# A change to a kernel

A Trainium2 kernel in Tile for eight cores. Each change is traced through the code before it is run; then its result is given, and at the end why.

## The inputs

From the reference program:

~~~python
kernel_name = 'mk_rec_standalone_d1_rec_r8_928428'
~~~

The reference program's inputs, by name, type and shape, before any split over the cores:

~~~text
r_strength: bfloat16 [512, 4, 4]
r_x: bfloat16 [512, 256]
L0_rec_er_W1: bfloat16 [256, 256]
L0_rec_er_b1: bfloat16 [256]
L0_rec_er_g1: bfloat16 [256]
L0_rec_er_be1: bfloat16 [256]
L0_rec_er_W2: bfloat16 [2048, 256]
L0_rec_er_b2: bfloat16 [2048]
L0_rec_ei_W1: bfloat16 [256, 256]
L0_rec_ei_b1: bfloat16 [256]
L0_rec_ei_g1: bfloat16 [256]
L0_rec_ei_be1: bfloat16 [256]
L0_rec_ei_W2: bfloat16 [2048, 256]
L0_rec_ei_b2: bfloat16 [2048]
L0_rec_Wq_r: bfloat16 [512, 512]
L0_rec_bq_r: bfloat16 [512]
L0_rec_Wq_i: bfloat16 [512, 512]
L0_rec_bq_i: bfloat16 [512]
L0_rec_Wk_r: bfloat16 [512, 512]
L0_rec_bk_r: bfloat16 [512]
L0_rec_Wk_i: bfloat16 [512, 512]
L0_rec_bk_i: bfloat16 [512]
L0_rec_Wv_r: bfloat16 [512, 512]
L0_rec_bv_r: bfloat16 [512]
L0_rec_Wv_i: bfloat16 [512, 512]
L0_rec_bv_i: bfloat16 [512]
L0_rec_Wo_r: bfloat16 [512, 512]
L0_rec_bo_r: bfloat16 [512]
L0_rec_Wo_i: bfloat16 [512, 512]
L0_rec_bo_i: bfloat16 [512]
L0_rec_int_Wr: bfloat16 [4, 512, 512]
L0_rec_int_Wi: bfloat16 [4, 512, 512]
L0_rec_meas_Mr: bfloat16 [512, 512]
L0_rec_meas_Mi: bfloat16 [512, 512]
L0_rec_post_W: bfloat16 [512, 512]
L0_rec_post_b: bfloat16 [512]
L0_rec_post_g: bfloat16 [512]
L0_rec_post_be: bfloat16 [512]
~~~

## The kernel

This version passes the check below.

~~~python
import numpy as np
import ml_dtypes
from concourse import mybir
AF = mybir.ActivationFunctionType
OP = mybir.AluOpType
AX = mybir.AxisListType
ET = mybir.EngineType
BF = mybir.dt.bfloat16
F32 = mybir.dt.float32
ALL = ("core_a", "core_b", "hbm")
P = "L0_rec_"
TINY = 2.0 ** -60
LNEXP = "natural_log_exp_and_others"
def input_shard_spec():
    return {"r_x": (ALL, None), "r_strength": (ALL, None, None)}
def _ap(t):
    return t[tuple(slice(None) for _ in t.shape)]
def _consts():
    c = np.zeros((128, 432), np.float32)
    p = np.arange(128)
    c[p, p] = 1.0
    for m in range(64):
        c[m + 64, 128 + m] = 1.0
        c[m, 128 + 64 + m] = -1.0
    c[p, 256 + p % 32] = 1.0
    c[p, 288 + p % 8] = 1.0
    c[p, 296 + p % 64] = 1.0
    c[p, 360 + p % 64] = -1.0
    c[:, 424:432] = np.where(p[:, None] % 8 == np.arange(8)[None], 0.0, -1e30)
    return c.astype(ml_dtypes.bfloat16)
def kernel(tc, ins, outs):
    with tc.manual_schedule(engines={ET.PE, ET.Activation, ET.DVE, ET.SP, ET.Pool}):
        _body(tc, ins, outs)
SEGS = ((0, 2, 256), (1, 4, 128), (3, 4, 128))
QS = ((0, 0, slice(0, 256, 2)), (0, 128, slice(256, 512, 2)), (1, 0, slice(1, 512, 4)), (2, 0, slice(3, 512, 4)))
def _body(tc, ins, outs):
    nc = tc.nc
    I = lambda n: _ap(ins[P + n])
    cdram = nc.inline_tensor(_consts(), "kconsts")
    with tc.sbuf_pool(name="w", bufs=1) as wp, tc.sbuf_pool(name="k", bufs=2) as kp, \
            tc.psum_pool(name="ps", bufs=8) as pp:
        def bank(dt=F32, n=512):
            return pp.tile([128, n], dt, name="bank", tag="bank")
        mm = nc.tensor.matmul
        V, A_, G = nc.vector, nc.scalar, nc.gpsimd
        rowt = wp.tile([1, 2, 256], BF, name="rowt")
        one1 = wp.tile([1, 64], BF, name="one1")
        V.memset(one1[:], 1.0)
        browA = wp.tile([128, 128], BF, name="browA")
        V.memset(browA[:], 0.0)
        zero = wp.tile([128, 512], BF, name="zero")
        V.memset(zero[:], 0.0)
        browB = wp.tile([128, 128], BF, name="browB")
        V.memset(browB[:], 0.0)
        cst = wp.tile([128, 432], BF, name="cst")
        ident = cst[:, 0:128]
        perm = cst[:, 128:256]
        msk = cst[:, 288:296]
        d64 = cst[:, 296:360]
        xn = wp.tile([64, 256], BF, name="xn")
        w1n = wp.tile([128, 2, 2, 256], BF, name="w1n")
        a128 = lambda n: I(n).rearrange("(a b) -> a b", b=128)
        a64 = lambda n: I(n).rearrange("(a b) -> a b", b=64)
        w2T = wp.tile([128, 2, 2, 2048], BF, name="w2T")
        w2n = wp.tile([128, 2, 16, 256], BF, name="w2n")
        G.dma_start(out=cst[:], in_=cdram[:, :])
        nc.sync.dma_start(out=xn[:], in_=_ap(ins["r_x"]))
        A_.dma_start(out=w1n[:, 0], in_=I("er_W1").rearrange("(c p) k -> p c k", p=128))
        nc.sync.dma_start(out=w1n[:, 1], in_=I("ei_W1").rearrange("(c p) k -> p c k", p=128))
        for r, t in enumerate(("er", "ei")):
            G.dma_start(out=rowt[:, r], in_=I(t + "_b1").unsqueeze(0))
        for r, t in enumerate(("er", "ei")):
            for g in range(4):
                nc.sync.dma_start(out=w2n[:, r, 4 * g:4 * g + 4],
                                  in_=I(t + "_W2")[512 * g:512 * g + 512].rearrange("(c p) k -> p c k", p=128))
        for r, t in enumerate(("er", "ei")):
            (A_ if r == 0 else G).dma_start(out=browA[2 * r:2 * r + 2, :], in_=a128(t + "_g1"))
            (A_ if r == 0 else G).dma_start(out=browA[4 + 2 * r:6 + 2 * r, :], in_=a128(t + "_be1"))
        for r, t in enumerate(("er", "ei")):
            (A_ if r == 0 else G).dma_start(out=browA[32 + 16 * r:48 + 16 * r, :], in_=a128(t + "_b2"))
        for o, nm in ((0, "bq"), (8, "bk")):
            for r, t in enumerate(("_r", "_i")):
                G.dma_start(out=browB[o:o + 8, 64 * r:64 * r + 64], in_=a64(nm + t))
        for r, t in enumerate(("_r", "_i")):
            G.dma_start(out=browB[16 + 4 * r:20 + 4 * r, :], in_=a128("bv" + t))
        A_.preload_act_table(AF.Gelu)
        st = wp.tile([128, 2, 4], BF, name="st")
        pbt = wp.tile([128, 3, 256], BF, name="pbt")
        BD = wp.tile([128, 8, 2, 128], BF, name="BD")
        def late_loads():
            for r, t in enumerate(("_r", "_i")):
                G.dma_start(out=browB[32 + 2 * r:34 + 2 * r, :], in_=a128("bq" + t)[0:2])
            for r, t in enumerate(("_r", "_i")):
                G.dma_start(out=browB[24 + 4 * r:28 + 4 * r, :], in_=a128("bo" + t))
            G.memset(BD[:], 0.0)
        def later_loads():
            for i in range(2):
                G.dma_start(out=st[64 * i:64 * i + 64],
                            in_=_ap(ins["r_strength"]).rearrange("b (s i) j -> i b s j", i=2)[i])
            for k, t in enumerate(("post_b", "post_g", "post_be")):
                for o in range(2):
                    G.dma_start(out=pbt[64 * o:64 * o + 64, k],
                                in_=I(t)[256 * o:256 * o + 256].unsqueeze(0).broadcast_to([64, 256]))
        wq = {}
        for nm in ("Wq", "Wk", "Wv", "Wo"):
            wq[nm] = wp.tile([128, 2, 4, 512], BF, name=nm)
            for r, t in enumerate(("_r", "_i")):
                nc.sync.dma_start_transpose(out=wq[nm][:, r], in_=I(nm + t))
        iw = []
        for s, (e0, es, w) in enumerate(SEGS):
            iw.append([wp.tile([128, 4, 4, w], BF, name=f"iw{s}{k}") for k in range(2)])
            for k, t in enumerate(("int_Wr", "int_Wi")):
                nc.sync.dma_start_transpose(out=iw[s][k][:].rearrange("p c n e -> p c (n e)"),
                                            in_=I(t).rearrange("n e k -> (n e) k")[e0::es])
        mw = wp.tile([128, 2, 4, 512], BF, name="mw")
        for r, t in enumerate(("meas_Mr", "meas_Mi")):
            nc.sync.dma_start_transpose(out=mw[:, r], in_=I(t))
        pw = wp.tile([128, 4, 512], BF, name="pw")
        nc.sync.dma_start_transpose(out=pw[:], in_=I("post_W"))
        onec = wp.tile([128, 1], BF, name="onec")
        V.memset(onec[:], 1.0)
        e8 = wp.tile([128, 1], F32, name="e8")
        V.memset(e8[:], 1e-8)
        l8 = wp.tile([128, 1], F32, name="l8")
        V.memset(l8[:], float(np.log(0.125)))
        nh = wp.tile([128, 1], F32, name="nh")
        V.memset(nh[:], -0.5)
        epsc = wp.tile([128, 2], F32, name="epsc")
        V.memset(epsc[:, 0:1], 0.0)
        V.memset(epsc[:, 1:2], 256 * 1e-5)
        tny = wp.tile([128, 1], F32, name="tny")
        V.memset(tny[:], TINY)
        def warm(n, w=512):
            wb = bank()
            for _ in range(n):
                mm(wb[:, 0:w], lhsT=zero[:, 0:128], rhs=zero[:, 0:w], start=True, stop=True)
        def rsqrt_pool(out, in_, eps, sgn=None):
            t = kp.tile([128, 1], F32, name="rsq")
            if sgn is None:
                V.tensor_scalar(t[:], in_, eps, None, OP.add)
            else:
                V.tensor_scalar(t[:], in_, sgn, eps, OP.mult, OP.add)
            G.tensor_tensor(out, t[:], nh[:], OP.pow)
        warm(6)
        tb = bank(BF, 1024)
        for c in range(2):
            nc.tensor.transpose(tb[:, 64 * c:64 * c + 64], xn[:, 128 * c:128 * c + 128], ident[0:64, 0:64])
        xT = wp.tile([128, 2, 64], BF, name="xT")
        V.tensor_copy(xT[:].rearrange("p a b -> p (a b)"), tb[:, 0:128])
        w1T = wp.tile([128, 2, 2, 256], BF, name="w1T")
        for r in range(2):
            tw = bank(BF, 1024)
            for k in range(2):
                for c in range(2):
                    nc.tensor.transpose(tw[:, 256 * k + 128 * c:256 * k + 128 * c + 128],
                                        w1n[:, r, c, 128 * k:128 * k + 128], ident)
            V.tensor_copy(w1T[:, r].rearrange("p a b -> p (a b)"), tw[:, 0:512])
        def w2t(r, g, eng):
            tw = bank(BF, 1024)
            for k in range(2):
                for c in range(4):
                    nc.tensor.transpose(tw[:, 512 * k + 128 * c:512 * k + 128 * c + 128],
                                        w2n[:, r, 4 * g + c, 128 * k:128 * k + 128], ident)
            if eng is None:
                A_.copy(w2T[:, r, 0, 512 * g:512 * g + 512], tw[:, 0:512])
                V.tensor_copy(w2T[:, r, 1, 512 * g:512 * g + 512], tw[:, 512:1024])
            else:
                eng(w2T[:, r, :, 512 * g:512 * g + 512], tw[:].rearrange("p (k m) -> p k m", k=2))
        hp = bank()
        for r in range(2):
            mm(hp[64 * r:64 * r + 64, 0:256], lhsT=one1[:], rhs=rowt[:, r], start=True, stop=False)
        for r in range(2):
            for k in range(2):
                mm(hp[64 * r:64 * r + 64, 0:256], lhsT=xT[:, k, :], rhs=w1T[:, r, k, :], start=False, stop=(k == 1))
        bs = kp.tile([128, 6], F32, name="bs")
        mv = kp.tile([128, 2], F32, name="mv")
        V.bn_stats(bs[:], hp[:, 0:256])
        V.bn_aggr(mv[:], bs[:])
        rst = kp.tile([128, 1], F32, name="rst")
        rsqrt_pool(rst[:], mv[:, 1:2], 1e-5)
        late_loads()
        w2t(0, 0, A_.copy)
        w2t(0, 1, V.tensor_copy)
        bps = bank(BF, 1024)
        nc.tensor.transpose(bps[:, 0:128], browA[:], ident)
        bcA = wp.tile([128, 64], F32, name="bcA")
        xh = wp.tile([128, 256], BF, name="xh")
        V.tensor_scalar(xh[:], hp[:, 0:256], mv[:, 0:1], rst[:], OP.subtract, OP.mult)
        V.tensor_copy(bcA[:], bps[:, 0:64])
        w2t(0, 2, A_.copy)
        w2t(0, 3, V.tensor_copy)
        tp = bank(BF, 1024)
        for c in range(2):
            nc.tensor.transpose(tp[:, 128 * c:128 * c + 128], xh[:, 128 * c:128 * c + 128], ident)
        hT = wp.tile([128, 2, 2, 64], BF, name="hT")
        for r in range(2):
            for c in range(2):
                A_.activation(hT[:, r, c, :], tp[:, 128 * c + 64 * r:128 * c + 64 * r + 64], AF.Gelu,
                              bias=bcA[:, 4 + 2 * r + c:5 + 2 * r + c], scale=bcA[:, 2 * r + c:2 * r + c + 1])
        sT = wp.tile([128, 2, 4, 256], BF, name="sT")
        def sproj(r):
            sps = [bank(), bank()]
            vec = (r,)
            for hb in range(2):
                for cc in range(2):
                    if hb not in vec:
                        a = 32 + 16 * r + 2 * hb + cc
                        sel = ident[:, a:a + 13:4].unsqueeze(1).unsqueeze(3).broadcast_to([128, 8, 4, 8])
                        mm(sps[hb][:, 256 * cc:256 * cc + 256], lhsT=browA[:], rhs=sel, start=(cc == 0), stop=False,
                           skip_group_check=True)
            for n, hb in ((0, 0), (0, 1), (1, 0), (1, 1), (2, 0), (2, 1), (3, 0), (3, 1)):
                for cc in range(2):
                    o = sps[hb][:, 256 * cc:256 * cc + 256].rearrange("p (g n b) -> p n g b", g=8, n=4)[:, n]
                    m0 = n * 512 + (2 * hb + cc) * 128
                    for k in range(2):
                        mm(o, lhsT=w2T[:, r, k, m0:m0 + 128], rhs=hT[:, r, k, :],
                           start=(hb in vec and k == 0 and n == 0 and cc == 0), stop=(k == 1), skip_group_check=True)
                if r == 0 and (n, hb) == (1, 1):
                    w2t(1, 2, V.tensor_copy)
                if n == 3:
                    dst = sT[:, r, 2 * hb:2 * hb + 2, :]
                    if hb in vec:
                        for cc in range(2):
                            a = 32 + 16 * r + 2 * hb + cc
                            V.tensor_tensor(dst[:, cc].rearrange("p (g n b) -> p g n b", g=8, n=4),
                                            sps[hb][:, 256 * cc:256 * cc + 256].rearrange(
                                                "p (g n b) -> p g n b", g=8, n=4),
                                            bcA[:, a:a + 13:4].unsqueeze(1).unsqueeze(3).broadcast_to([128, 8, 4, 8]),
                                            OP.add)
                    else:
                        A_.copy(dst.rearrange("p a b -> p (a b)"), sps[hb][:])
        w2t(1, 0, V.tensor_copy)
        w2t(1, 1, A_.copy)
        sproj(0)
        w2t(1, 3, V.tensor_copy)
        sproj(1)
        bpb = bank(BF, 1024)
        nc.tensor.transpose(bpb[:, 0:128], browB[:], ident)
        bcB = wp.tile([128, 36], F32, name="bcB")
        V.tensor_copy(bcB[:], bpb[:, 0:36])
        later_loads()
        S = wp.tile([128, 2, 2, 128], BF, name="S")
        G.tensor_tensor(S[:].rearrange("p a c (j b) -> p (a c j) b", b=64),
                        st[:].rearrange("p a j -> p (a j)").unsqueeze(2).broadcast_to([128, 8, 64]),
                        d64.unsqueeze(1).broadcast_to([128, 8, 64]), OP.mult)
        avg = wp.tile([128, 2, 64], F32, name="avg")
        G.tensor_scalar(avg[:], d64.unsqueeze(1).broadcast_to([128, 2, 64]), 1.0 / 512, None, OP.mult)
        qT = wp.tile([128, 8, 256], BF, name="qT")
        qP = wp.tile([128, 8, 256], BF, name="qP")
        kT = wp.tile([128, 8, 256], BF, name="kT")
        vv = wp.tile([128, 2, 2, 512], BF, name="vv")
        def proj(nm, dst, bo, hp_, eng):
            ps = bank()
            for q in range(2):
                h = 2 * hp_ + q
                for k in range(4):
                    for r in range(2):
                        mm(ps[64 * r:64 * r + 64, 256 * q:256 * q + 256], lhsT=wq[nm][:, r, k, 64 * h:64 * h + 64],
                           rhs=sT[:, r, k, :], start=(k == 0), stop=(k == 3))
            if eng == 0:
                for q in range(2):
                    h = 2 * hp_ + q
                    A_.activation(dst[:, h, :], ps[:, 256 * q:256 * q + 256], AF.Identity, bias=bcB[:, bo + h:bo + h + 1])
            else:
                V.tensor_tensor(dst[:, 2 * hp_:2 * hp_ + 2, :], ps[:].rearrange("p (a b) -> p a b", a=2),
                                bcB[:, bo + 2 * hp_:bo + 2 * hp_ + 2].unsqueeze(2).broadcast_to([128, 2, 256]), OP.add)
            return ps
        def qproj(hp_):
            ps = proj("Wq", qT, 0, hp_, 0)
            hs = slice(2 * hp_, 2 * hp_ + 2)
            v = ps[:].rearrange("p (a b) -> p a b", a=2)
            bias = bcB[:, hs].unsqueeze(2).broadcast_to([128, 2, 256])
            V.tensor_tensor(qP[0:64, hs, :], v[64:128], bias[64:128], OP.add)
            V.scalar_tensor_tensor(qP[64:128, hs, :], v[0:64], -1.0, bias[0:64], OP.mult, OP.subtract)
        def qpair(r):
            ps = bank()
            for p in range(2):
                for k in range(4):
                    mm(ps[:, 256 * p:256 * p + 256], lhsT=wq["Wq"][:, r, k, 128 * p:128 * p + 128], rhs=sT[:, r, k, :],
                       start=(p == 0 and k == 0), stop=(k == 3), skip_group_check=True)
            v = ps[:].rearrange("p (a b) -> p a b", a=2)
            b0 = 32 + 2 * r
            for o in range(2):
                sl = slice(64 * o, 64 * o + 64)
                hs = slice(o, 4, 2)
                bias = bcB[sl, b0:b0 + 2].unsqueeze(2).broadcast_to([64, 2, 256])
                for p in range(2):
                    A_.activation(qT[64 * r:64 * r + 64, 2 * p + o, :], ps[sl, 256 * p:256 * p + 256], AF.Identity,
                                  bias=bcB[sl, b0 + p:b0 + p + 1])
                if r == 1:
                    V.tensor_tensor(qP[0:64, hs, :], v[sl], bias, OP.add)
                else:
                    V.scalar_tensor_tensor(qP[64:128, hs, :], v[sl], -1.0, bias, OP.mult, OP.subtract)
        def scores(hc):
            sc = bank()
            mm(sc[:], lhsT=ident,
               rhs=cst[:, 424:432].unsqueeze(1).broadcast_to([128, 64, 8]), start=True, stop=False,
               skip_group_check=True)
            for a in range(2):
                lq = (qT, qP)[a]
                for hh in range(4):
                    h = 4 * hc + hh
                    for t in range(2):
                        c0 = 256 * a + 32 * (2 * hh + t)
                        for j in range(4):
                            g = 128 * t + 32 * j
                            mm(sc[32 * j:32 * j + 32, c0:c0 + 32],
                               lhsT=lq[:, h, g:g + 32], rhs=kT[:, h, g:g + 32], start=False, stop=True,
                               skip_group_check=True)
            return sc
        def softmax_ops(hc, sc):
            red = kp.tile([128, 64], F32, name="red")
            m2 = kp.tile([128, 32], F32, name="m2")
            mg = kp.tile([128, 8, 4], F32, name="mg")
            mx = kp.tile([128, 8], F32, name="mx")
            sm = kp.tile([128, 8], F32, name="sm")
            wt = kp.tile([128, 8, 4], BF, name="wt")
            we = kp.tile([128, 8, 32], BF, name="we")
            wT = kp.tile([128, 8, 32], BF, name="wT")
            def bd(j, eng):
                o = BD[32 * j:32 * j + 32, 4 * hc:4 * hc + 4, :, 32 * j:32 * j + 32].rearrange("p h t f -> p (h t) f")
                eng(o, wT[32 * j:32 * j + 32])
            return dict(
                red=lambda: V.tensor_reduce(red[:], sc[:].rearrange("p (g b) -> p g b", b=8), AX.X, OP.max),
                sq=lambda: V.tensor_tensor(red[:], red[:], red[:], OP.mult),
                m2=lambda: V.tensor_tensor(m2[:], red[:, 0:32], red[:, 32:64], OP.add),
                ln=lambda: A_.activation(m2[:], m2[:], AF.Ln, bias=e8[:]),
                mag=lambda: A_.activation(mg[:].rearrange("p a b -> p (a b)"), m2[:], AF.Exp, bias=l8[:], scale=0.5),
                mx=lambda: V.tensor_reduce(mx[:], mg[:], AX.X, OP.max),
                sub=lambda: V.tensor_tensor(mg[:], mg[:], mx[:].unsqueeze(2).broadcast_to([128, 8, 4]), OP.subtract),
                exp=lambda: A_.activation(mg[:], mg[:], AF.Exp),
                sum=lambda: V.tensor_reduce(sm[:], mg[:], AX.X, OP.add),
                rec=lambda: V.reciprocal(sm[:], sm[:]),
                wt=lambda: V.tensor_tensor(wt[:], mg[:], sm[:].unsqueeze(2).broadcast_to([128, 8, 4]), OP.mult),
                we=lambda: V.tensor_tensor(we[:].rearrange("p a (b c) -> p (a b) c", c=8),
                                           wt[:].rearrange("p a b -> p (a b)").unsqueeze(2).broadcast_to([128, 32, 8]),
                                           msk.unsqueeze(1).broadcast_to([128, 32, 8]), OP.mult),
                tr=lambda: V.transpose(wT[:].rearrange("p a b -> p (a b)"), we[:].rearrange("p a b -> p (a b)")),
                bd0=lambda: [bd(j, V.tensor_copy) for j in range(2)],
                bd1=lambda: [bd(j, V.tensor_copy) for j in range(2, 4)],
                bdx=lambda: [bd(j, e) for j, e in enumerate((V.tensor_copy, G.tensor_copy, V.tensor_copy, G.tensor_copy))],
                bdm=lambda: [bd(j, e) for j, e in enumerate((V.tensor_copy, V.tensor_copy, A_.copy, G.tensor_copy))],
            )
        def steps(ops, names):
            for n in names.split():
                ops[n]()
        def vproj(t, r, eng):
            ps = bank()
            for k in range(4):
                mm(ps[:], lhsT=sT[:, r, k, 128 * t:128 * t + 128], rhs=wq["Wv"][:, r, k, :], start=(k == 0), stop=(k == 3))
            (A_.copy if eng == 0 else V.tensor_copy)(vv[:, t, r, :], ps[:])
        oT = [wp.tile([128, 4, 256], BF, name=f"oT{r}") for r in range(2)]
        def attn_out(hc, r, obs):
            for cc in range(2):
                ob = obs[r, cc] = bank()
                for t in range(2):
                    for par in range(2):
                        h = 4 * hc + 2 * cc + par
                        mm(ob[64 * par:64 * par + 64, 128 * t:128 * t + 128],
                           lhsT=vv[:, t, r, 64 * h:64 * h + 64], rhs=BD[:, h, t, :], start=True, stop=True)
        def out_evac(hc, r, cc, ob, eng):
            b = bcB[:, 16 + 4 * r + 2 * hc + cc:17 + 4 * r + 2 * hc + cc]
            if eng == 0:
                A_.activation(oT[r][:, 2 * hc + cc, :], ob[:, 0:256], AF.Identity, bias=b)
            else:
                V.tensor_scalar(oT[r][:, 2 * hc + cc, :], ob[:, 0:256], b, None, OP.add)
        aT = [wp.tile([128, 4, 4, 2, 32], BF, name=f"aT{r}") for r in range(3)]
        wops = {}
        def wo(hc, r, ep):
            if hc == 0:
                wops[r, ep] = bank()
            ps = wops[r, ep]
            for e2 in range(2):
                ec = 2 * ep + e2
                o = ps[:, 256 * e2:256 * e2 + 256].rearrange("p (n g f) -> p g n f", n=4, g=8)
                for c in (2 * hc, 2 * hc + 1):
                    mm(o, lhsT=wq["Wo"][:, r, c, 128 * ec:128 * ec + 128], rhs=oT[r][:, c, :],
                       start=(c == 0 and e2 == 0), stop=(c == 3), skip_group_check=True)
            if hc == 1:
                b0 = 24 + 4 * r + 2 * ep
                dst = aT[r][:, 2 * ep:2 * ep + 2].rearrange("p e n t f -> p e (n t f)")
                if r == 1:
                    for e2 in range(2):
                        A_.activation(dst[:, e2], ps[:, 256 * e2:256 * e2 + 256], AF.Identity,
                                      bias=bcB[:, b0 + e2:b0 + e2 + 1])
                else:
                    V.tensor_tensor(dst, ps[:].rearrange("p (e f) -> p e f", e=2),
                                    bcB[:, b0:b0 + 2].unsqueeze(2).broadcast_to([128, 2, 256]), OP.add)
        def neg(ep):
            V.tensor_scalar(aT[2][:, 2 * ep:2 * ep + 2].rearrange("p e n t f -> p (e n t f)"),
                            aT[1][:, 2 * ep:2 * ep + 2].rearrange("p e n t f -> p (e n t f)"), -1.0, None, OP.mult)
        RI = [None] * 4
        def integ(q_, w):
            s, c0, _ = QS[q_]
            if RI[q_] is None:
                RI[q_] = bank()
            kq = [(k, q) for k in range(4) for q in range(2)]
            if q_ == 0:
                kq = [(k + 2 * g, q) for g in range(2) for q in (1, 0) for k in range(2)]
            for i, (k, q) in enumerate(kq):
                a = aT[((0, 2), (1, 0))[q][w]]
                for n in range(4):
                    h, f = 64 * (n % 2), 256 * q + 128 * (n // 2)
                    mm(RI[q_][h:h + 64, f:f + 128], lhsT=a[:, k, n].rearrange("p t f -> p (t f)"),
                       rhs=iw[s][w][:, k, n, c0:c0 + 128], start=(w == 0 and i == 0 and n < 2),
                       stop=(w == 1 and k == 3), skip_group_check=True)
        class Quarter:
            def __init__(self, i):
                self.i = i
                self.sq = wp.tile([128, 2, 256], BF, name=f"sqr{i}")
                self.rib = wp.tile([128, 2, 256], BF, name=f"rib{i}")
                self.m2 = wp.tile([128, 256], BF, name=f"mq{i}")
                self.lg = wp.tile([128, 256], F32, name=f"lg{i}")
                self.rv = wp.tile([128, 256], BF, name=f"rv{i}")
                self.z = wp.tile([128, 256], BF, name=f"z{i}")
                self.u = wp.tile([128, 2, 256], BF, name=f"u{i}")
                self.c = wp.tile([128, 2, 256], BF, name=f"c{i}")
            def sq3(self):
                A_.activation(self.sq[:].rearrange("p q f -> p (q f)"), RI[self.i][:], AF.Square)
                V.tensor_tensor(self.m2[:], self.sq[:, 0], self.sq[:, 1], OP.add)
                A_.copy(self.rib[:].rearrange("p q f -> p (q f)"), RI[self.i][:])
            def sqr(self, rib_act):
                A_.activation(self.sq[:].rearrange("p q f -> p (q f)"), RI[self.i][:], AF.Square)
                V.tensor_tensor(self.m2[:], self.sq[:, 0], self.sq[:, 1], OP.add)
                (A_.copy if rib_act else V.tensor_copy)(self.rib[:].rearrange("p q f -> p (q f)"), RI[self.i][:])
            def lnexp(self):
                G.tensor_scalar(self.z[:], self.m2[:], 0.0, None, OP.is_equal)
                A_.activation(self.lg[:], self.m2[:], AF.Ln, bias=tny[:])
                A_.activation(self.rv[:], self.lg[:], AF.Exp, scale=-0.5)
            def unit(self):
                V.tensor_tensor(self.u[:], self.rib[:], self.rv[:].unsqueeze(1).broadcast_to([128, 2, 256]), OP.mult)
            def mix_u(self):
                self.A = bank()
                av = self.A[:].rearrange("p (q d e) -> p q d e", q=2, d=2)
                for d in range(2):
                    for i in range(2):
                        mm(av[:, :, d], lhsT=S[:, i, d], rhs=self.u[:, :, 128 * i:128 * i + 128],
                           start=(d == 0 and i == 0), stop=(i == 1), skip_group_check=True)
            def mix_z(self, zsep=False):
                self.C = bank()
                for d in range(2):
                    for i in range(2):
                        mm(self.C[:, 128 * d:128 * d + 128], lhsT=S[:, i, d], rhs=self.z[:, 128 * i:128 * i + 128],
                           start=(d == 0 and i == 0), stop=(zsep and i == 1), skip_group_check=True)
            def vsum(self):
                V.tensor_tensor(self.rv[:], self.c[:, 0], self.c[:, 1], OP.add)
                V.tensor_tensor(self.rv[:], self.C[:, 0:256], self.rv[:], OP.add)
            def dots(self):
                V.tensor_tensor(self.c[:].rearrange("p q f -> p (q f)"), self.A[:],
                                self.u[:].rearrange("p q f -> p (q f)"), OP.mult)
            def mix_split(self):
                self.Ad = [bank(), bank()]
                self.Cd = [bank(), bank()]
                for d in range(2):
                    for i in range(2):
                        mm(self.Ad[d][:, 0:256].rearrange("p (q e) -> p q e", q=2), lhsT=S[:, i, d],
                           rhs=self.u[:, :, 128 * i:128 * i + 128], start=(i == 0), stop=(i == 1))
                for d in range(2):
                    for i in range(2):
                        mm(self.Cd[d][:, 0:128], lhsT=S[:, i, d], rhs=self.z[:, 128 * i:128 * i + 128],
                           start=(i == 0), stop=False, skip_group_check=True)
            def dots_split(self, d):
                f = slice(128 * d, 128 * d + 128)
                V.tensor_tensor(self.c[:, :, f], self.Ad[d][:, 0:256].rearrange("p (q e) -> p q e", q=2),
                                self.u[:, :, f], OP.mult)
            def dsum_split(self, d):
                f = slice(128 * d, 128 * d + 128)
                for q in range(2):
                    mm(self.Cd[d][:, 0:128], lhsT=ident, rhs=self.c[:, q, f], start=False, stop=(q == 1),
                       skip_group_check=True)
            def weigh_split(self, d):
                V.tensor_tensor(tq[:, d, :, QS[self.i][2]], self.rib[:, :, 128 * d:128 * d + 128],
                                self.Cd[d][:, 0:128].unsqueeze(1).broadcast_to([128, 2, 128]), OP.mult)
            def dsum(self):
                for q in range(2):
                    mm(self.C[:, 0:256], lhsT=ident, rhs=self.c[:, q], start=False, stop=(q == 1), skip_group_check=True)
            def ccopy(self):
                A_.copy(self.rv[:], self.C[:, 0:256])
            def weigh(self, eng, copied=False, qs=(0, 1)):
                out = tq[:, :, :, QS[self.i][2]].rearrange("p t q e -> p q t e")
                cv = (self.rv[:] if copied else self.C[:, 0:256]).rearrange("p (t e) -> p t e", t=2)
                for q in qs:
                    eng.tensor_tensor(out[:, q], self.rib[:, q].rearrange("p (t e) -> p t e", t=2), cv, OP.mult)
        tq = wp.tile([128, 2, 2, 512], BF, name="tq")
        def tail():
            sps = [bank(), bank()]
            s3 = wp.tile([128, 4, 3, 64], BF, name="s3")
            for cp in range(2):
                v = sps[cp][:, 0:256].rearrange("p (c k b) -> p c k b", c=2, k=2)
                for cc in range(2):
                    for q in range(2):
                        for i in range(2):
                            e = 128 * (2 * cp + cc)
                            mm(v[:, cc, q, :], lhsT=tq[:, i, q, e:e + 128], rhs=d64, start=(i == 0), stop=(i == 1))
                (V.tensor_copy if cp == 0 else A_.copy)(s3[:, 2 * cp:2 * cp + 2, 1:3], v)
            for cp in range(2):
                V.tensor_scalar(s3[:, 2 * cp:2 * cp + 2, 0], s3[:, 2 * cp:2 * cp + 2, 2], -1.0, None, OP.mult)
            warm(1)
            ssq = wp.tile([128, 4, 2, 64], BF, name="ssq")
            V.tensor_tensor(ssq[:], s3[:, :, 1:3], s3[:, :, 1:3], OP.mult)
            amp = wp.tile([128, 4, 64], BF, name="amp")
            po = bank()
            npb = bank()
            mps = [bank(), bank()]
            for op_ in range(2):
                mp = mps[op_]
                for w, k in ((0, 1), (1, 0)):
                    for d in range(4):
                        for o2 in range(2):
                            oc = 2 * op_ + o2
                            mm(mp[:, 128 * o2:128 * o2 + 128], lhsT=mw[:, w, d, 128 * oc:128 * oc + 128],
                               rhs=s3[:, d, k:k + 2].rearrange("p q b -> p (q b)"),
                               start=(w == 0 and d == 0 and o2 == 0), stop=(w == 1 and d == 3), skip_group_check=True)
            for d in range(4):
                for q in range(2):
                    for o in range(2):
                        mm(npb[64 * o:64 * o + 64, 0:1], lhsT=ssq[:, d, q, :], rhs=onec[:],
                           start=(d == 0 and q == 0), stop=(d == 3 and q == 1))
            msq = [kp.tile([128, 2, 2, 64], F32, name="msq") for _ in range(2)]
            ma = [kp.tile([128, 2, 64], F32, name="ma") for _ in range(2)]
            def msquare(op_):
                A_.activation(msq[op_][:].rearrange("p o q b -> p (o q b)"), mps[op_][:, 0:256], AF.Square)
                V.tensor_tensor(ma[op_][:], msq[op_][:, :, 0, :], msq[op_][:, :, 1, :], OP.add)
            def mroot(op_):
                A_.activation(amp[:, 2 * op_:2 * op_ + 2], ma[op_][:], AF.Exp, scale=0.5)
            msquare(0)
            A_.activation(ma[0][:], ma[0][:], AF.Ln, bias=tny[:])
            msquare(1)
            mroot(0)
            A_.activation(ma[1][:], ma[1][:], AF.Ln, bias=tny[:])
            mroot(1)
            A_.preload_act_table(AF.Gelu)
            rn = kp.tile([128, 1], F32, name="rn")
            rsqrt_pool(rn[:], npb[:, 0:1], 1e-8)
            ap_ = bank()
            am_ = bank()
            av_ = avg[:].rearrange("p a b -> p (a b)")
            mm(ap_[:, 1:2], lhsT=av_, rhs=epsc[:, 1:2], start=True, stop=False, skip_group_check=True)
            for k in range(4):
                for o in range(2):
                    mm(po[64 * o:64 * o + 64, 0:256], lhsT=amp[:, k, :], rhs=pw[:, k, 256 * o:256 * o + 256],
                       start=(k == 0), stop=(k == 3))
            warm(2)
            y = kp.tile([128, 256], F32, name="y")
            sums = kp.tile([128, 2], F32, name="sums")
            V.scalar_tensor_tensor(y[:], po[:, 0:256], rn[:], pbt[:, 0, :], OP.mult, OP.add, accum_out=sums[:, 0:1])
            y2 = kp.tile([128, 256], F32, name="y2")
            V.scalar_tensor_tensor(y2[:], y[:], 1.0, y[:], OP.mult, OP.mult, accum_out=sums[:, 1:2])
            mm(am_[:, 0:1], lhsT=av_, rhs=sums[:, 0:1], start=True, stop=True)
            me = kp.tile([128, 2], F32, name="me")
            V.tensor_scalar(me[:, 0:1], am_[:, 0:1], -1.0, None, OP.mult)
            V.tensor_scalar(me[:, 1:2], me[:, 0:1], me[:, 0:1], -1.0, OP.mult, OP.mult)
            mm(ap_[:, 1:2], lhsT=av_, rhs=sums[:, 1:2], start=False, stop=True, skip_group_check=True)
            nv = kp.tile([128, 1], F32, name="nv")
            V.tensor_scalar(nv[:], ap_[:, 1:2], me[:, 1:2], None, OP.add)
            rs2 = kp.tile([128, 1], F32, name="rs2")
            G.tensor_tensor(rs2[:], nv[:], nh[:], OP.pow)
            V.scalar_tensor_tensor(y[:], y[:], me[:, 0:1], pbt[:, 1, :], OP.add, OP.mult)
            V.scalar_tensor_tensor(y[:], y[:], rs2[:], pbt[:, 2, :], OP.mult, OP.add)
            return y
        qpair(0)
        qpair(1)
        for i in range(2, 4):
            qproj(i)
        proj("Wk", kT, 8, 0, 0)
        proj("Wk", kT, 8, 1, 0)
        A_.preload_act_table_set(LNEXP)
        proj("Wk", kT, 8, 2, 1)
        sc0 = scores(0)
        s0 = softmax_ops(0, sc0)
        steps(s0, "red sq m2 ln mag")
        proj("Wk", kT, 8, 3, 1)
        steps(s0, "mx sub exp")
        vproj(0, 1, 0)
        sc1 = scores(1)
        s1 = softmax_ops(1, sc1)
        steps(s0, "sum rec")
        steps(s1, "red")
        steps(s0, "wt")
        steps(s1, "sq")
        steps(s0, "we")
        steps(s1, "m2")
        steps(s0, "tr bdx")
        vproj(1, 1, 0)
        steps(s1, "ln mag")
        vproj(0, 0, 0)
        steps(s1, "mx sub exp")
        vproj(1, 0, 0)
        steps(s1, "sum rec wt we")
        ob0 = {}
        attn_out(0, 1, ob0)
        out_evac(0, 1, 0, ob0[1, 0], 0)
        out_evac(0, 1, 1, ob0[1, 1], 1)
        warm(1)
        attn_out(0, 0, ob0)
        steps(s1, "tr bdm")
        wo(0, 1, 0)
        out_evac(0, 0, 0, ob0[0, 0], 0)
        wo(0, 1, 1)
        out_evac(0, 0, 1, ob0[0, 1], 1)
        ob1 = {}
        for r in (1, 0):
            attn_out(1, r, ob1)
            for cc in range(2):
                out_evac(1, r, cc, ob1[r, cc], cc)
        wo(0, 0, 0)
        wo(0, 0, 1)
        wo(1, 1, 0)
        wo(1, 0, 0)
        wo(1, 1, 1)
        wo(1, 0, 1)
        neg(0)
        neg(1)
        Q = [Quarter(i) for i in range(4)]
        integ(0, 0)
        integ(0, 1)
        Q[0].sqr(False)
        Q[0].lnexp()
        Q[0].unit()
        integ(1, 0)
        integ(1, 1)
        Q[1].sqr(False)
        Q[1].lnexp()
        integ(2, 0)
        Q[1].unit()
        integ(2, 1)
        Q[0].mix_u()
        Q[0].mix_z(True)
        Q[0].dots()
        Q[2].sqr(True)
        Q[2].lnexp()
        Q[0].vsum()
        Q[0].weigh(G, True)
        integ(3, 0)
        integ(3, 1)
        Q[2].unit()
        Q[1].mix_u()
        Q[2].mix_u()
        Q[1].mix_z()
        Q[2].mix_z()
        Q[3].sq3()
        Q[1].dots()
        Q[3].lnexp()
        Q[2].dots()
        warm(1, 128)
        Q[1].dsum()
        Q[1].ccopy()
        Q[1].weigh(G, True)
        Q[2].dsum()
        Q[2].ccopy()
        Q[3].unit()
        Q[3].mix_split()
        Q[2].weigh(V, qs=(0,))
        Q[2].weigh(G, True, qs=(1,))
        Q[3].dots_split(0)
        Q[3].dots_split(1)
        warm(1, 128)
        Q[3].dsum_split(0)
        Q[3].dsum_split(1)
        warm(2)
        Q[3].weigh_split(0)
        Q[3].weigh_split(1)
        yo = wp.tile([128, 256], BF, name="yo")
        every = wp.tile([128, 8, 256], BF, name="every")
        ov = _ap(outs[0]).rearrange("(r b) (o f) -> o b r f", r=8, o=2)
        parts = [slice(0, 24), slice(24, 64), slice(64, 104), slice(104, 128)]
        with tc.collective(replica_groups=[list(range(8))], shared_outs=[every[p] for p in parts], sems=len(parts)) as cc:
            y = tail()
            A_.activation(yo[:], y[:], AF.Gelu)
            for i, p in enumerate(parts):
                cc.remote_dma_broadcast_einops(every[p], yo[p], remote_sem=cc.sems[i], repeat="R p f -> S p R f")
            for i, p in enumerate(parts):
                cc.wait_inc(cc.sems[i], 16, acquire=[every[p]])
        for i, p in enumerate(parts):
            (nc.sync if i % 2 == 0 else A_).dma_start(out=ov[p.start // 64, p.start % 64:p.start % 64 + p.stop - p.start],
                                                      in_=every[p])
~~~

## The check

Each version is built for the chip and then run in the instruction-level simulator with its race detector on. The run must end, and the outputs must be finite and agree with the reference within bounds. A version can fail by a data race, a semaphore race, a deadlock, NaN or inf, wrong values, a read of memory that it has not written, or a refusal by the build. The simulator fills memory that was never written with NaN and refuses most reads of bytes that still belong to an earlier tile. Tile gives a tile its slot at its first write; tiles of one tag take their slots in the order in which the code first writes them, while other ready work may be reordered; a deadlock over slots is found when the kernel is built.

## Change 1, to the kernel above

~~~diff
--- before.py
+++ after.py
@@ -89,7 +89,8 @@
         BD = wp.tile([128, 8, 2, 128], BF, name="BD")
         def late_loads():
             for r, t in enumerate(("_r", "_i")):
-                G.dma_start(out=browB[32 + 2 * r:34 + 2 * r, :], in_=a128("bq" + t)[0:2])
+                for o, nm in ((32, "bq"), (36, "bk")):
+                    G.dma_start(out=browB[o + 2 * r:o + 2 * r + 2, :], in_=a128(nm + t)[0:2])
             for r, t in enumerate(("_r", "_i")):
                 G.dma_start(out=browB[24 + 4 * r:28 + 4 * r, :], in_=a128("bo" + t))
             G.memset(BD[:], 0.0)
@@ -125,9 +126,6 @@
         V.memset(l8[:], float(np.log(0.125)))
         nh = wp.tile([128, 1], F32, name="nh")
         V.memset(nh[:], -0.5)
-        epsc = wp.tile([128, 2], F32, name="epsc")
-        V.memset(epsc[:, 0:1], 0.0)
-        V.memset(epsc[:, 1:2], 256 * 1e-5)
         tny = wp.tile([128, 1], F32, name="tny")
         V.memset(tny[:], TINY)
         def warm(n, w=512):
@@ -236,9 +234,8 @@
         sproj(1)
         bpb = bank(BF, 1024)
         nc.tensor.transpose(bpb[:, 0:128], browB[:], ident)
-        bcB = wp.tile([128, 36], F32, name="bcB")
-        V.tensor_copy(bcB[:], bpb[:, 0:36])
-        later_loads()
+        bcB = wp.tile([128, 40], F32, name="bcB")
+        V.tensor_copy(bcB[:], bpb[:, 0:40])
         S = wp.tile([128, 2, 2, 128], BF, name="S")
         G.tensor_tensor(S[:].rearrange("p a c (j b) -> p (a c j) b", b=64),
                         st[:].rearrange("p a j -> p (a j)").unsqueeze(2).broadcast_to([128, 8, 64]),
@@ -265,32 +262,25 @@
                 V.tensor_tensor(dst[:, 2 * hp_:2 * hp_ + 2, :], ps[:].rearrange("p (a b) -> p a b", a=2),
                                 bcB[:, bo + 2 * hp_:bo + 2 * hp_ + 2].unsqueeze(2).broadcast_to([128, 2, 256]), OP.add)
             return ps
-        def qproj(hp_):
-            ps = proj("Wq", qT, 0, hp_, 0)
-            hs = slice(2 * hp_, 2 * hp_ + 2)
-            v = ps[:].rearrange("p (a b) -> p a b", a=2)
-            bias = bcB[:, hs].unsqueeze(2).broadcast_to([128, 2, 256])
-            V.tensor_tensor(qP[0:64, hs, :], v[64:128], bias[64:128], OP.add)
-            V.scalar_tensor_tensor(qP[64:128, hs, :], v[0:64], -1.0, bias[0:64], OP.mult, OP.subtract)
-        def qpair(r):
+        def qturn(hs):
+            V.tensor_copy(qP[0:64, hs, :], qT[64:128, hs, :])
+            V.tensor_scalar(qP[64:128, hs, :], qT[0:64, hs, :], -1.0, None, OP.mult)
+        def pair(nm, dst, r, b0, engs):
             ps = bank()
             for p in range(2):
                 for k in range(4):
-                    mm(ps[:, 256 * p:256 * p + 256], lhsT=wq["Wq"][:, r, k, 128 * p:128 * p + 128], rhs=sT[:, r, k, :],
+                    mm(ps[:, 256 * p:256 * p + 256], lhsT=wq[nm][:, r, k, 128 * p:128 * p + 128], rhs=sT[:, r, k, :],
                        start=(p == 0 and k == 0), stop=(k == 3), skip_group_check=True)
-            v = ps[:].rearrange("p (a b) -> p a b", a=2)
-            b0 = 32 + 2 * r
+            b0 += 2 * r
             for o in range(2):
                 sl = slice(64 * o, 64 * o + 64)
-                hs = slice(o, 4, 2)
-                bias = bcB[sl, b0:b0 + 2].unsqueeze(2).broadcast_to([64, 2, 256])
-                for p in range(2):
-                    A_.activation(qT[64 * r:64 * r + 64, 2 * p + o, :], ps[sl, 256 * p:256 * p + 256], AF.Identity,
-                                  bias=bcB[sl, b0 + p:b0 + p + 1])
-                if r == 1:
-                    V.tensor_tensor(qP[0:64, hs, :], v[sl], bias, OP.add)
+                if engs[o] == 0:
+                    for p in range(2):
+                        A_.activation(dst[64 * r:64 * r + 64, 2 * p + o, :], ps[sl, 256 * p:256 * p + 256], AF.Identity,
+                                      bias=bcB[sl, b0 + p:b0 + p + 1])
                 else:
-                    V.scalar_tensor_tensor(qP[64:128, hs, :], v[sl], -1.0, bias, OP.mult, OP.subtract)
+                    V.tensor_tensor(dst[64 * r:64 * r + 64, o:4:2, :], ps[sl].rearrange("p (a b) -> p a b", a=2),
+                                    bcB[sl, b0:b0 + 2].unsqueeze(2).broadcast_to([64, 2, 256]), OP.add)
         def scores(hc):
             sc = bank()
             mm(sc[:], lhsT=ident,
@@ -532,10 +522,8 @@
             A_.preload_act_table(AF.Gelu)
             rn = kp.tile([128, 1], F32, name="rn")
             rsqrt_pool(rn[:], npb[:, 0:1], 1e-8)
-            ap_ = bank()
             am_ = bank()
             av_ = avg[:].rearrange("p a b -> p (a b)")
-            mm(ap_[:, 1:2], lhsT=av_, rhs=epsc[:, 1:2], start=True, stop=False, skip_group_check=True)
             for k in range(4):
                 for o in range(2):
                     mm(po[64 * o:64 * o + 64, 0:256], lhsT=amp[:, k, :], rhs=pw[:, k, 256 * o:256 * o + 256],
@@ -545,25 +533,31 @@
             sums = kp.tile([128, 2], F32, name="sums")
             V.scalar_tensor_tensor(y[:], po[:, 0:256], rn[:], pbt[:, 0, :], OP.mult, OP.add, accum_out=sums[:, 0:1])
             y2 = kp.tile([128, 256], F32, name="y2")
-            V.scalar_tensor_tensor(y2[:], y[:], 1.0, y[:], OP.mult, OP.mult, accum_out=sums[:, 1:2])
+            V.scalar_tensor_tensor(y2[:], y[:], 1.0 / 512, y[:], OP.mult, OP.mult, accum_out=sums[:, 1:2])
             mm(am_[:, 0:1], lhsT=av_, rhs=sums[:, 0:1], start=True, stop=True)
-            me = kp.tile([128, 2], F32, name="me")
-            V.tensor_scalar(me[:, 0:1], am_[:, 0:1], -1.0, None, OP.mult)
-            V.tensor_scalar(me[:, 1:2], me[:, 0:1], me[:, 0:1], -1.0, OP.mult, OP.mult)
-            mm(ap_[:, 1:2], lhsT=av_, rhs=sums[:, 1:2], start=False, stop=True, skip_group_check=True)
+            m2 = kp.tile([128, 1], F32, name="m2")
+            A_.activation(m2[:], am_[:, 0:1], AF.Square)
+            me = kp.tile([128, 1], F32, name="me")
+            A_.mul(me[:], am_[:, 0:1], -1.0)
+            oth = kp.tile([128, 1], F32, name="oth")
+            for o in range(2):
+                V.tensor_scalar(oth[64 * o:64 * o + 64], sums[64 - 64 * o:128 - 64 * o, 1:2], 1e-5, None, OP.add)
             nv = kp.tile([128, 1], F32, name="nv")
-            V.tensor_scalar(nv[:], ap_[:, 1:2], me[:, 1:2], None, OP.add)
+            V.scalar_tensor_tensor(nv[:], oth[:], sums[:, 1:2], m2[:], OP.add, OP.subtract)
             rs2 = kp.tile([128, 1], F32, name="rs2")
             G.tensor_tensor(rs2[:], nv[:], nh[:], OP.pow)
-            V.scalar_tensor_tensor(y[:], y[:], me[:, 0:1], pbt[:, 1, :], OP.add, OP.mult)
+            V.scalar_tensor_tensor(y[:], y[:], me[:], pbt[:, 1, :], OP.add, OP.mult)
             V.scalar_tensor_tensor(y[:], y[:], rs2[:], pbt[:, 2, :], OP.mult, OP.add)
             return y
-        qpair(0)
-        qpair(1)
-        for i in range(2, 4):
-            qproj(i)
-        proj("Wk", kT, 8, 0, 0)
-        proj("Wk", kT, 8, 1, 0)
+        pair("Wq", qT, 0, 32, (0, 0))
+        later_loads()
+        pair("Wq", qT, 1, 32, (0, 1))
+        qturn(slice(0, 4))
+        proj("Wq", qT, 0, 2, 0)
+        proj("Wq", qT, 0, 3, 1)
+        qturn(slice(4, 8))
+        pair("Wk", kT, 0, 36, (0, 1))
+        pair("Wk", kT, 1, 36, (0, 1))
         A_.preload_act_table_set(LNEXP)
         proj("Wk", kT, 8, 2, 1)
         sc0 = scores(0)
@@ -577,23 +571,21 @@
         steps(s0, "sum rec")
         steps(s1, "red")
         steps(s0, "wt")
-        steps(s1, "sq")
-        steps(s0, "we")
-        steps(s1, "m2")
-        steps(s0, "tr bdx")
+        steps(s1, "sq m2")
+        steps(s0, "we tr bdx")
         vproj(1, 1, 0)
         steps(s1, "ln mag")
         vproj(0, 0, 0)
         steps(s1, "mx sub exp")
         vproj(1, 0, 0)
-        steps(s1, "sum rec wt we")
+        steps(s1, "sum rec wt")
         ob0 = {}
         attn_out(0, 1, ob0)
         out_evac(0, 1, 0, ob0[1, 0], 0)
         out_evac(0, 1, 1, ob0[1, 1], 1)
         warm(1)
         attn_out(0, 0, ob0)
-        steps(s1, "tr bdm")
+        steps(s1, "we tr bdm")
         wo(0, 1, 0)
         out_evac(0, 0, 0, ob0[0, 0], 0)
         wo(0, 1, 1)
@@ -650,10 +642,10 @@
         Q[2].ccopy()
         Q[3].unit()
         Q[3].mix_split()
-        Q[2].weigh(V, qs=(0,))
         Q[2].weigh(G, True, qs=(1,))
         Q[3].dots_split(0)
         Q[3].dots_split(1)
+        Q[2].weigh(V, qs=(0,))
         warm(1, 128)
         Q[3].dsum_split(0)
         Q[3].dsum_split(1)
@@ -663,7 +655,7 @@
         yo = wp.tile([128, 256], BF, name="yo")
         every = wp.tile([128, 8, 256], BF, name="every")
         ov = _ap(outs[0]).rearrange("(r b) (o f) -> o b r f", r=8, o=2)
-        parts = [slice(0, 24), slice(24, 64), slice(64, 104), slice(104, 128)]
+        parts = [slice(32 * i, 32 * i + 32) for i in range(4)]
         with tc.collective(replica_groups=[list(range(8))], shared_outs=[every[p] for p in parts], sems=len(parts)) as cc:
             y = tail()
             A_.activation(yo[:], y[:], AF.Gelu)
~~~

### Trace

1. The diff, hunk by hunk.
- `late_loads`: adds DMAs of the first two `bk` rows into `browB[36 + 2r : 38 + 2r]`, for r = 0, 1.
- Constants: `epsc` and its two memsets go.
- `bcB` grows from 36 to 40 columns, and the `later_loads()` call after it goes.
- `qproj` and `qpair` become `qturn` and a general `pair`, which touch `qT`, `qP`, `kT`, one bank per `pair`.
- `tail`: `ap_` and its two matmuls go; new `m2`, `me` [128,1], `oth`; `y2` is scaled by 1/512.
- Call sequence: `pair`/`qturn` calls, with `later_loads()` after the first `pair`; K heads 0-3 use `pair`.
- Softmax steps reordered; `Q[2].weigh(V, ...)` moved later.
- `parts` becomes four slices of 32 partitions.

2. The bias rows. For r = 0 the new lines write `browB[32:34]` (bq) and `browB[36:38]` (bk); for r = 1, `browB[34:36]` and `browB[38:40]`. The other rows in use are 0:8 and 8:16 (bq and bk by 64), 16:24 (bv), 24:32 (bo), so nothing overlaps. `late_loads()` is called before `nc.tensor.transpose(bpb[:, 0:128], browB[:], ident)`, and `V.tensor_copy(bcB[:], bpb[:, 0:40])` then holds the four new columns 36 to 39. `V.memset(browB[:], 0.0)` comes earlier. Closed by the 40-column copy.

3. Who uses `epsc`? Its only reader is the `mm(ap_[:, 1:2], ...)` with `rhs=epsc[:, 1:2]`, and that line is removed in the same change. No name dangles.

4. Moved load. `later_loads` is the only function that writes `st` and `pbt`:
`G.dma_start(out=st[64 * i:64 * i + 64], in_=...)` for i = 0, 1. Question: which lines read `st`, and are they still behind the call? The reader is
`G.tensor_tensor(S[:]..., st[:].rearrange("p a j -> p (a j)").unsqueeze(2).broadcast_to([128, 8, 64]), d64..., OP.mult)`.
This line stands at body level, directly after `V.tensor_copy(bcB[:], bpb[:, 0:40])`. It is not inside a function, so it executes as the body is walked.

5. The order in which the body is walked is now: transposes, `sproj(0)`, `sproj(1)`, `bcB` copy, `S` from `st`, `avg`, then only definitions up to `tail`, then `pair("Wq", qT, 0, 32, (0, 0))`, then `later_loads()`. The sole write of `st` therefore follows its sole read. Is there an earlier write? The allocation `st = wp.tile([128, 2, 4], BF, name="st")` is no write, no memset names `st`, and `late_loads`, which does run earlier, touches `browB` and `BD` only. Nothing closes the suspicion.

6. Could the dependency tracking turn the read around? Dependencies are taken from the access history in the order the code writes the instructions. A read followed by a later write gives an order in which the write stays behind the read; it never makes the read stay behind the write. Both are also issued by Pool, with the read first. Moreover, a tile takes its slot at its first write, so at the read of `st` there is no slot yet that belongs to it. All 128 partitions × 8 values are read unwritten. Whether this is met at build or at the read in simulation, it is a read of memory that nobody has written. If it were allowed through, `S` would be NaN and feed `mix_u` and `mix_z`.

7. `pbt`, the other target, is read only in `tail`, long after the new call site. That half of the move is sound.

8. `pair` for Wq, r = 0: p = 0 multiplies weight columns 0:128, i.e. heads 0 and 1; partitions 64·o of the bank hold head 2p + o. The activation writes `qT[0:64, 2p + o]` with `bcB[sl, 32 + p]`; row 32 + p of `browB` is `a128("bq_r")[p]`, whose entry 64·o + d is head 2p + o, so the bias fits. With engs value 1 the destination `o:4:2` selects heads o and o + 2, matching the two column halves. One PSUM input and one SBUF input, the latter with a matching start partition: legal. For Wk the base is 36 + 2r, columns 36 to 39, in range.

9. `qturn(slice(0, 4))`: qP low half takes the imaginary half of `qT`, high half takes minus the real half; the old code gave −v − bias, the same. Heads 0-3 are written by both `pair` calls before it, heads 4-7 by the two `proj` calls before the second `qturn`. Values agree apart from rounding.

10. The tail. `sums[:, 1:2]` now holds the sum of squares over one 256-wide half, divided by 512. `oth` takes the other half plus 1e-5: o = 0 reads partitions 64:128 into 0:64, o = 1 the reverse. Then `nv = oth + sums − m2`, where `m2` is the square of the mean out of `am_`, since `av_` holds 1/512 where p and column agree modulo 64. The result is variance plus 1e-5, as before. In `nv`, both tensor inputs start at partition 0. The `m2` name shares the tag of the [128,32] softmax tiles; a slot is sized to the largest, and those tiles are finished by then.

11. Remaining moves. `steps(s1, "sq m2")` before `we` of s0 uses separate tiles. `we` of s1 moves behind `attn_out(0, 0, ob0)`, still before its `tr`. `Q[2].weigh(V, qs=(0,))` still reads `C` of quarter 2 after `dsum`. `parts` covers 0 to 128 in 32s; start // 64 gives 0, 0, 1, 1, and no slice crosses 64.

12. Weighing. The only fault found is certain on every schedule: `S` is built from `st` before any instruction writes it. It is met far ahead of any output, so the forecast is a refused read of unwritten memory. NaN reaching the outputs is the lesser alternative, should the read itself go unremarked.

Verdict before the run: it reads memory that it has not written, or goes out of bounds (chance of passing: 3 in 100).

### Result

The version read memory that it had not written, or went out of bounds.

~~~text
concourse.bass_interp.WorkerFailure: Worker process crashed during simulation: 1 (exit code 1), 2 (exit code 1), 3 (exit code 1), 4 (exit code 1), 5 (exit code 1), 6 (exit code 1), 7 (exit code 1), 8 (exit code 1)
Worker 1 raised RuntimeError: Attempt to read data for sbuf tensor st_146 (id: 16) accessed memory that's uninitialized
(The other workers' errors are in this exception's `raised`, and on stderr.)
~~~

## Trying a fix

Steps 4 to 6 found it: `st_146` in the message is the tile `st`, read while building `S` before `later_loads()` fills it, and all eight workers raise it. The product moves behind the relocated call, because restoring the early call would undo the postponed loads.

~~~diff
--- before.py
+++ after.py
@@ -238,7 +238,4 @@
         V.tensor_copy(bcB[:], bpb[:, 0:40])
         S = wp.tile([128, 2, 2, 128], BF, name="S")
-        G.tensor_tensor(S[:].rearrange("p a c (j b) -> p (a c j) b", b=64),
-                        st[:].rearrange("p a j -> p (a j)").unsqueeze(2).broadcast_to([128, 8, 64]),
-                        d64.unsqueeze(1).broadcast_to([128, 8, 64]), OP.mult)
         avg = wp.tile([128, 2, 64], F32, name="avg")
         G.tensor_scalar(avg[:], d64.unsqueeze(1).broadcast_to([128, 2, 64]), 1.0 / 512, None, OP.mult)
@@ -552,4 +549,7 @@
         pair("Wq", qT, 0, 32, (0, 0))
         later_loads()
+        G.tensor_tensor(S[:].rearrange("p a c (j b) -> p (a c j) b", b=64),
+                        st[:].rearrange("p a j -> p (a j)").unsqueeze(2).broadcast_to([128, 8, 64]),
+                        d64.unsqueeze(1).broadcast_to([128, 8, 64]), OP.mult)
         pair("Wq", qT, 1, 32, (0, 1))
         qturn(slice(0, 4))
~~~

Both `st` transfers now precede the product in code order, so it waits for them, and `S` is still written before the first `mix_u`. Pool holds no work that the first Wq pair needs, so no cycle arises, and no tile or PSUM bank is added. The remaining risk is a second fault hidden by the early crash, in the rewritten variance, the four 32-partition broadcasts or the moved `weigh`; their arithmetic and bank order look sound. Chance of passing: 89 in 100.

The patched version passed the check.

The pass confirms that the product, traced behind `later_loads()`, finds `st` written; the patched version was not run on a chip. It cures the fault and keeps the loads postponed, giving up only the early place of the `S` product. The other hunks passed together, none tested alone. The first cause says "all eight workers raise it": eight crashed, but the printed error is worker 1's alone. It also says that Pool holds no work that the first Wq pair needs: Pool issues the loads of the bias rows that reach `bcB`, and computes `rst`. That work stands before the moved product, so the product adds no cycle there.

## Why change 1 failed

The rule that decides the case is that a dependency follows the order in which the code writes the instructions, and unwritten memory may not be read as an operand of `tensor_tensor`, as `st` is here. The second half comes from the statement of the check; the first is how Tile tracks accesses, and the passing patch agrees with it. Before the change, these lines were protected by `later_loads()` standing just above the `S` line. On a chip (not run) `S` would be built from whatever SBUF held, before the strengths are loaded, so `mix_u` and `mix_z` would get wrong weights: real harm.

The trace in hindsight. The forecast was right and for the right cause. Steps 4 and 5 decided it, by asking where the reader of `st` stands and finding that its writer is called later in the body; both hold. Step 6 left open whether the build or the simulation would object; the message shows the simulation, with the build passed. Its remark that `st` has no slot yet at the read is not tested by the message. The closings of steps 2, 3 and 7 to 11 agree with the patched version, which keeps all those edits and passes. No second fault showed, and the decision rested on no left-out line.

To carry over. When a call that loads several tiles is moved later, list every tile it writes and find each tile's first reader in traced order, including instructions at body level that stay where they were.
